# A change to a kernel

A Trainium2 kernel in Tile for eight cores. Each change is traced through the code before it is run; then its result is given, and at the end why.

## The inputs

From the reference program:

~~~python
kernel_name = 'mk_audio_tower_d1_tok_audfeat1024_r4_6f4d16'
~~~

The reference program's inputs, by name, type and shape, before any split over the cores:

~~~text
x: bfloat16 [8, 750, 256]
L0_tok_conv_w: bfloat16 [256, 256, 2]
L0_tok_conv_b: bfloat16 [256]
L0_tok_ln_gamma: bfloat16 [256]
L0_tok_ln_beta: bfloat16 [256]
L0_attn_Wq: bfloat16 [1024, 256]
L0_attn_Wk: bfloat16 [256, 256]
L0_attn_Wv: bfloat16 [256, 256]
L0_attn_Wo: bfloat16 [256, 1024]
L0_ffn_wg1: bfloat16 [256, 64]
L0_ffn_bg1: bfloat16 [64]
L0_ffn_wg2: bfloat16 [64, 8]
L0_ffn_w_in: bfloat16 [8, 256, 512]
L0_ffn_w_out: bfloat16 [8, 512, 256]
~~~

## The kernel

This version passes the check below.

~~~python
import concourse.bass as bass
from concourse import mybir
F32 = mybir.dt.float32
BF16 = mybir.dt.bfloat16
F16 = mybir.dt.float16
ACT = mybir.ActivationFunctionType
ALU = mybir.AluOpType
AX = mybir.AxisListType
NT = 3
L = 750
S = 375
D = 256
NE = 8
EPS = 1e-5
LAST = S - 2 * 128
def input_shard_spec():
    return {"x": (("core_a", "core_b", "hbm"), None, None)}
def kernel(tc, ins, outs):
    nc = tc.nc
    pe, dve, act, pool, sp = nc.tensor, nc.vector, nc.scalar, nc.gpsimd, nc.sync
    out = outs[0]
    with (
        tc.tile_pool(name="const", bufs=1) as const,
        tc.tile_pool(name="wk", bufs=2) as wk,
        tc.tile_pool(name="att", bufs=3) as att,
        tc.tile_pool(name="psS", bufs=2, space=bass.MemoryType.PSUM) as psS,
        tc.tile_pool(name="psT", bufs=2, space=bass.MemoryType.PSUM) as psT,
        tc.tile_pool(name="psM", bufs=2, space=bass.MemoryType.PSUM) as psM,
    ):
        def ct(shape, dt, name):
            return const.tile(shape, dt, name=name)
        x_sb = ct([128, NT, 512], BF16, "x_sb")
        dve.memset(x_sb[:, 2, :], 0.0)
        xv = ins["x"].rearrange("a (t k) c -> (a t) (k c)", k=2)
        sp.dma_start(out=x_sb[:, 0, :], in_=xv[0:128])
        cw_sb = ct([128, 2, 512], BF16, "cw_sb")
        act.dma_start(out=cw_sb[:], in_=ins["L0_tok_conv_w"].rearrange("(h p) i k -> p h (i k)", p=128))
        sp.dma_start(out=x_sb[:, 1, :], in_=xv[128:256])
        sp.dma_start(out=x_sb[0:LAST, 2, :], in_=xv[256:S])
        gam = ct([128, D], BF16, "gam")
        bet = ct([128, D], BF16, "bet")
        cb = ct([128, D], BF16, "cb")
        pool.dma_start(out=cb[:], in_=ins["L0_tok_conv_b"][:].partition_broadcast(128))
        pool.dma_start(out=gam[:], in_=ins["L0_tok_ln_gamma"][:].partition_broadcast(128))
        pool.dma_start(out=bet[:], in_=ins["L0_tok_ln_beta"][:].partition_broadcast(128))
        wq_sb = ct([128, 8, D], BF16, "wq_sb")
        wqv = ins["L0_attn_Wq"].rearrange("(x u j d) c -> u x d j c", x=2, u=2, j=4, d=64)
        for u in range(2):
            for xx in range(2):
                act.dma_start(out=wq_sb[u * 64:(u + 1) * 64, xx * 4:(xx + 1) * 4, :], in_=wqv[u, xx])
        wk_sb = ct([128, 2, D], BF16, "wk_sb")
        act.dma_start(out=wk_sb[:], in_=ins["L0_attn_Wk"].rearrange("(h p) c -> p h c", p=128))
        wv_sb = ct([128, 2, D], BF16, "wv_sb")
        act.dma_start(out=wv_sb[:], in_=ins["L0_attn_Wv"].rearrange("(h p) c -> p h c", p=128))
        wo_sb = ct([128, 2, 1024], BF16, "wo_sb")
        sp.dma_start(out=wo_sb[:], in_=ins["L0_attn_Wo"].rearrange("(h p) c -> p h c", p=128))
        wg1 = ct([128, 2, 64], BF16, "wg1")
        sp.dma_start(out=wg1[:], in_=ins["L0_ffn_wg1"].rearrange("(k p) g -> p k g", p=128))
        bg1b = ct([64, 1], BF16, "bg1b")
        sp.dma_start(out=bg1b[:], in_=ins["L0_ffn_bg1"].rearrange("(g o) -> g o", o=1))
        wg2b = ct([64, NE], BF16, "wg2b")
        sp.dma_start(out=wg2b[:], in_=ins["L0_ffn_wg2"][:, :])
        win = ct([128, NE, 2, 512], BF16, "win")
        wout = ct([128, NE, 4, D], BF16, "wout")
        for e in range(NE):
            sp.dma_start(out=win[:, e], in_=ins["L0_ffn_w_in"][e].rearrange("(k p) f -> p k f", p=128))
            sp.dma_start(out=wout[:, e], in_=ins["L0_ffn_w_out"][e].rearrange("(f p) d -> p f d", p=128))
        idb = ct([128, 128], BF16, "idb")
        idh = ct([128, 128], F16, "idh")
        cmask = ct([128, 128], F16, "cmask")
        emask = ct([128, 128], F16, "emask")
        for t in (idb, idh):
            dve.memset(t[:], 0.0)
            pool.affine_select(out=t[:], in_=t[:], compare_op=ALU.not_equal, fill=1.0, base=0,
                               pattern=[[-1, 128]], channel_multiplier=1)
        dve.memset(cmask[:], 0.0)
        pool.affine_select(out=cmask[:], in_=cmask[:], compare_op=ALU.is_ge, fill=-100.0, base=0,
                           pattern=[[-1, 128]], channel_multiplier=1)
        dve.memset(emask[:], 0.0)
        pool.affine_select(out=emask[:], in_=emask[:], compare_op=ALU.is_gt, fill=-100.0, base=0,
                           pattern=[[1, 128]], channel_multiplier=-1)
        nhalf = ct([128, 1], F32, "nhalf")
        dve.memset(nhalf[:], -0.5)
        econ = ct([128, NE], F32, "econ")
        dve.memset(econ[:], 2.718281828459045)
        bg1 = ct([64, 1], F32, "bg1")
        pool.tensor_copy(out=bg1[:], in_=bg1b[:])
        wg2 = ct([64, NE], F32, "wg2")
        pool.tensor_copy(out=wg2[:], in_=wg2b[:])
        def transposes(blocks, dst, copy):
            pt = psT.tile([128, 8, 128], BF16, name="pt")
            for k, b in enumerate(blocks):
                pe.transpose(pt[:, k, :], b, idb[:])
            copy(out=dst, in_=pt[:, 0:len(blocks), :])
        cwT = ct([128, 4, D], BF16, "cwT")
        cwv = cw_sb[:].rearrange("p h (i k) -> p h k i", k=2)
        transposes([cwv[:, h, j // 2, (j % 2) * 128:(j % 2 + 1) * 128] for j in range(4) for h in range(2)],
                   cwT[:].rearrange("p j (h o) -> p (j h) o", h=2), dve.tensor_copy)
        xT = ct([128, 4, NT, 128], BF16, "xT")
        xs = ct([128, NT, D], F32, "xs")
        h_sb = ct([128, NT, D], F32, "h_sb")
        xnT = ct([128, 2, NT, 128], BF16, "xnT")
        def rstd_of(mv, name):
            ve = wk.tile([128, 1], F32, name=name + "v")
            pool.tensor_scalar(out=ve[:], in0=mv[:, 1:2], scalar1=EPS, scalar2=None, op0=ALU.add)
            r = wk.tile([128, 1], F32, name=name + "r")
            pool.tensor_tensor(out=r[:], in0=ve[:], in1=nhalf[:], op=ALU.pow)
            return r
        def norm(src, dst, name):
            st = wk.tile([128, 6], F32, name=name + "st")
            dve.bn_stats(out=st[:], in_=src)
            mv = wk.tile([128, 2], F32, name=name + "mv")
            dve.bn_aggr(out=mv[:], in_=st[:])
            r = rstd_of(mv, name)
            dve.tensor_scalar(out=dst, in0=src, scalar1=mv[:, 0:1], scalar2=r[:], op0=ALU.subtract, op1=ALU.mult)
        for i in range(NT):
            transposes([x_sb[:, i, j * 128:(j + 1) * 128] for j in range(4)], xT[:, :, i, :], act.copy)
            pool.tensor_tensor(out=xs[:, i, :], in0=x_sb[:, i, 0:256], in1=x_sb[:, i, 256:512], op=ALU.add)
            dve.scalar_tensor_tensor(out=xs[:, i, :], in0=xs[:, i, :], scalar=0.5, in1=cb[:], op0=ALU.mult, op1=ALU.add)
            ps = psM.tile([128, 512], F32, name="m")
            for j in range(4):
                pe.matmul(ps[:, 0:D], lhsT=xT[:, j, i, :], rhs=cwT[:, j, :], start=(j == 0), stop=(j == 3))
            y = wk.tile([128, D], F32, name="y")
            dve.tensor_tensor(out=y[:], in0=ps[:, 0:D], in1=xs[:, i, :], op=ALU.add)
            yn = wk.tile([128, D], F32, name="yn")
            norm(y[:], yn[:], "n0")
            dve.tensor_tensor(out=yn[:], in0=yn[:], in1=gam[:], op=ALU.mult)
            dve.tensor_tensor(out=h_sb[:, i, :], in0=yn[:], in1=bet[:], op=ALU.add)
            xn = wk.tile([128, D], BF16, name="xn")
            norm(h_sb[:, i, :], xn[:], "n1")
            transposes([xn[:, 0:128], xn[:, 128:256]], xnT[:, :, i, :], act.copy)
        wqT = ct([128, 2, 8, 128], BF16, "wqT")
        for kc in range(2):
            transposes([wq_sb[:, m, kc * 128:(kc + 1) * 128] for m in range(8)], wqT[:, kc], dve.tensor_copy)
        wkvT = ct([128, 2, 512], BF16, "wkvT")
        transposes([w[:, hh, kc * 128:(kc + 1) * 128] for kc in range(2) for w in (wk_sb, wv_sb) for hh in range(2)],
                   wkvT[:].rearrange("p k (m c) -> p (k m) c", m=4), dve.tensor_copy)
        woT = ct([128, 8, D], BF16, "woT")
        for ch in range(2):
            transposes([wo_sb[:, ch, m * 128:(m + 1) * 128] for m in range(8)],
                       woT[:, :, ch * 128:(ch + 1) * 128], dve.tensor_copy)
        QT = ct([128, 8, NT, 128], BF16, "QT")
        KT = ct([128, 2, NT, 128], BF16, "KT")
        V = ct([128, NT, 4, 65], BF16, "V")
        dve.memset(V[:], 1.0)
        xa = xnT[:].rearrange("p k t n -> p k (t n)")
        for xx in range(2):
            ps = psM.tile([128, 512], F32, name="m")
            for kc in range(2):
                pe.matmul(ps[:, 0:384], lhsT=wkvT[:, kc, xx * 128:(xx + 1) * 128], rhs=xa[:, kc, :], start=(kc == 0), stop=(kc == 1))
            dve.tensor_copy(out=KT[:, xx].rearrange("p t n -> p (t n)"), in_=ps[:, 0:384])
        for i in range(NT):
            ps = psM.tile([128, 512], F32, name="m")
            for kc in range(2):
                pe.matmul(ps[:, 0:D], lhsT=xnT[:, kc, i, :], rhs=wkvT[:, kc, 256:512], start=(kc == 0), stop=(kc == 1))
            dve.tensor_copy(out=V[:, i, :, 0:64], in_=ps[:, 0:D].rearrange("p (g d) -> p g d", g=4))
        for m in range(8):
            ps = psM.tile([128, 512], F32, name="m")
            for kc in range(2):
                pe.matmul(ps[:, 0:384], lhsT=wqT[:, kc, m, :], rhs=xa[:, kc, :], start=(kc == 0), stop=(kc == 1))
            (act.copy if m % 2 else dve.tensor_copy)(out=QT[:, m].rearrange("p t n -> p (t n)"), in_=ps[:, 0:384])
        SC = 1.0 / 8.0 / 30.0
        O_sb = [ct([128, 16, 64], BF16, "O%d" % i) for i in range(NT)]
        def attention(i):
            K = (i + 1) * 128
            nj = 4 >> i
            if i == 2:
                nj = 1
            nh = 2 * nj
            KA = KT[:].rearrange("p x t n -> p x (t n)")
            for xx in range(2):
                for j0 in range(0, 4, nj):
                    s = psS.tile([128, 2, 512], F32, name="s")
                    for jj in range(nj):
                        for u in range(2):
                            pe.matmul(s[:, u, jj * K:(jj + 1) * K],
                                      lhsT=QT[u * 64:(u + 1) * 64, xx * 4 + j0 + jj, i, :],
                                      rhs=KA[u * 64:(u + 1) * 64, xx, 0:K], start=True, stop=True)
                    t = att.tile([128, nh, K], F16, name="t%d" % i)
                    tu = t[:].rearrange("p (u j) k -> p u (j k)", u=2)
                    act.activation(out=tu, in_=s[:, :, 0:nj * K], func=ACT.Tanh, scale=SC)
                    pool.tensor_tensor(out=t[:, :, K - 128:K], in0=t[:, :, K - 128:K],
                                       in1=cmask[:].unsqueeze(1).to_broadcast([128, nh, 128]), op=ALU.add)
                    if i == 2:
                        pool.tensor_tensor(out=t[:, :, 0:128], in0=t[:, :, 0:128],
                                           in1=emask[:].unsqueeze(1).to_broadcast([128, nh, 128]), op=ALU.add)
                    f1 = att.tile([128, nh, K // 2], F16, name="f1%d" % i)
                    dve.tensor_tensor(out=f1[:], in0=t[:, :, 0:K // 2], in1=t[:, :, K // 2:K], op=ALU.max)
                    f2 = att.tile([128, nh, K // 4], F16, name="f2%d" % i)
                    dve.tensor_tensor(out=f2[:], in0=f1[:, :, 0:K // 4], in1=f1[:, :, K // 4:K // 2], op=ALU.max)
                    mx = att.tile([128, nh], F32, name="mx%d" % i)
                    dve.tensor_reduce(out=mx[:], in_=f2[:], axis=AX.X, op=ALU.max)
                    nm = att.tile([128, nh], F32, name="nm%d" % i)
                    dve.tensor_scalar(out=nm[:], in0=mx[:], scalar1=-30.0, scalar2=None, op0=ALU.mult)
                    p = att.tile([128, nh, K], F16, name="p%d" % i)
                    for hh in range(nh):
                        act.activation(out=p[:, hh, :], in_=t[:, hh, :], func=ACT.Exp, scale=30.0, bias=nm[:, hh:hh + 1])
                    nb = i + 1
                    pt = psT.tile([128, 8, 128], F16, name="pt")
                    for hh in range(nh):
                        for b in range(nb):
                            pe.transpose(pt[:, hh * nb + b, :], p[:, hh, b * 128:(b + 1) * 128], idh[:])
                    pT = att.tile([128, 8, 128], F16, name="pT")
                    dve.tensor_copy(out=pT[:, 0:nh * nb, :], in_=pt[:, 0:nh * nb, :])
                    for u in range(2):
                        o = psM.tile([128, 512], F32, name="m")
                        ov = o[:, 0:nj * 65].rearrange("p (j d) -> p j d", j=nj)
                        for jj in range(nj):
                            hh = u * nj + jj
                            for b in range(nb):
                                pe.matmul(ov[:, jj, :], lhsT=pT[:, hh * nb + b, :], rhs=V[:, b, 2 * xx + u, :],
                                          start=(b == 0), stop=(b == nb - 1))
                        rc = att.tile([128, nj, 1], F32, name="rc%d" % i)
                        dve.reciprocal(out=rc[:], in_=ov[:, :, 64:65])
                        h0 = 4 * (2 * xx + u) + j0
                        dve.tensor_tensor(out=O_sb[i][:, h0:h0 + nj, :], in0=ov[:, :, 0:64],
                                          in1=rc[:].to_broadcast([128, nj, 64]), op=ALU.mult)
        h2 = ct([128, NT, D], F32, "h2")
        x2T = ct([128, NT, 2, 128], BF16, "x2T")
        gates = ct([128, NT, NE], F32, "gates")
        def project(i):
            of = O_sb[i][:].rearrange("p h d -> p (h d)")
            oT = wk.tile([128, 8, 128], BF16, name="oT")
            transposes([of[:, m * 128:(m + 1) * 128] for m in range(8)], oT[:], dve.tensor_copy)
            ps = psM.tile([128, 512], F32, name="m")
            for m in range(8):
                pe.matmul(ps[:, 0:D], lhsT=oT[:, m, :], rhs=woT[:, m, :], start=(m == 0), stop=(m == 7))
            dve.tensor_tensor(out=h2[:, i, :], in0=ps[:, 0:D], in1=h_sb[:, i, :], op=ALU.add)
            xn2 = wk.tile([128, D], BF16, name="xn2")
            norm(h2[:, i, :], xn2[:], "n2")
            transposes([xn2[:, 0:128], xn2[:, 128:256]], x2T[:, i], dve.tensor_copy)
        def route(i):
            ps = psM.tile([128, 512], F32, name="m")
            for kc in range(2):
                pe.matmul(ps[0:64, 0:128], lhsT=wg1[:, kc, :], rhs=x2T[:, i, kc, :], start=(kc == 0), stop=(kc == 1))
            gT = wk.tile([64, 128], F32, name="gT")
            act.activation(out=gT[:], in_=ps[0:64, 0:128], func=ACT.Gelu, bias=bg1[:], scale=1.0)
            lp = psM.tile([128, 512], F32, name="m")
            pe.matmul(lp[:, 0:NE], lhsT=gT[:], rhs=wg2[:], start=True, stop=True)
            lg = wk.tile([128, NE], F32, name="lg")
            dve.tensor_copy(out=lg[:], in_=lp[:, 0:NE])
            mx = wk.tile([128, 8], F32, name="mx8")
            dve.max(out=mx[:], in_=lg[:])
            dl = wk.tile([128, NE], F32, name="dl")
            dve.tensor_scalar(out=dl[:], in0=lg[:], scalar1=mx[:, 0:1], scalar2=None, op0=ALU.subtract)
            ex = wk.tile([128, NE], F32, name="ex")
            pool.tensor_tensor(out=ex[:], in0=econ[:], in1=dl[:], op=ALU.pow)
            sm = wk.tile([128, 1], F32, name="sm")
            dve.tensor_reduce(out=sm[:], in_=ex[:], axis=AX.X, op=ALU.add)
            rs = wk.tile([128, 1], F32, name="rs")
            dve.reciprocal(out=rs[:], in_=sm[:])
            sel = wk.tile([128, NE], F32, name="sel")
            dve.tensor_scalar(out=sel[:], in0=lg[:], scalar1=mx[:, 1:2], scalar2=rs[:], op0=ALU.is_ge, op1=ALU.mult)
            dve.tensor_tensor(out=gates[:, i, :], in0=ex[:], in1=sel[:], op=ALU.mult)
        ob = [ct([128, D], BF16, "ob%d" % i) for i in range(NT)]
        def moe(i):
            acc = h2[:, i, :]
            for e0 in range(0, NE, 2):
                hp = psS.tile([128, 2, 512], F32, name="s")
                for ee in range(2):
                    for f in range(4):
                        for kc in range(2):
                            pe.matmul(hp[:, ee, f * 128:(f + 1) * 128], lhsT=win[:, e0 + ee, kc, f * 128:(f + 1) * 128],
                                      rhs=x2T[:, i, kc, :], start=(kc == 0), stop=(kc == 1))
                hT = att.tile([128, 2, 4, 128], BF16, name="hT")
                act.activation(out=hT[:].rearrange("p e f n -> p e (f n)"), in_=hp[:], func=ACT.Gelu)
                op = psM.tile([128, 512], F32, name="m")
                for ee in range(2):
                    for f in range(4):
                        pe.matmul(op[:, ee * D:(ee + 1) * D], lhsT=hT[:, ee, f, :], rhs=wout[:, e0 + ee, f, :],
                                  start=(f == 0), stop=(f == 3))
                for ee in range(2):
                    e = e0 + ee
                    if e == NE - 1:
                        dst = ob[i][:]
                    else:
                        nacc = wk.tile([128, D], F32, name="acc")
                        dst = nacc[:]
                    dve.scalar_tensor_tensor(out=dst, in0=op[:, ee * D:(ee + 1) * D], scalar=gates[:, i, e:e + 1],
                                             in1=acc, op0=ALU.mult, op1=ALU.add)
                    acc = dst
        ev = [ct([128, 8, D], BF16, "ev%d" % i) for i in range(NT)]
        for i in range(NT):
            attention(i)
            project(i)
        with tc.collective(replica_groups=[list(range(8))], shared_outs=[e[:] for e in ev], sems=NT) as cc:
            for i in range(NT):
                route(i)
                moe(i)
                inc = cc.remote_dma_broadcast_einops(ev[i][:], ob[i][:], remote_sem=cc.sems[i], repeat="R p f -> S p R f")
                cc.wait_inc(cc.sems[i], inc, acquire=[ev[i][:]])
                n = 128 if i < 2 else LAST
                sp.dma_start(out=out[:, i * 128:i * 128 + n, :].rearrange("r p f -> p r f"), in_=ev[i][0:n])
~~~

## The check

Each version is built for the chip and then run in the instruction-level simulator with its race detector on. The run must end, and the outputs must be finite and agree with the reference within bounds. A version can fail by a data race, a semaphore race, a deadlock, NaN or inf, wrong values, a read of memory that it has not written, or a refusal by the build. The simulator fills memory that was never written with NaN and refuses most reads of bytes that still belong to an earlier tile. Tile gives a tile its slot at its first write; tiles of one tag take their slots in the order in which the code first writes them, while other ready work may be reordered; a deadlock over slots is found when the kernel is built.

## Change 1, to the kernel above

~~~diff
--- before.py
+++ after.py
@@ -21,203 +21,221 @@
     out = outs[0]
     with (
         tc.tile_pool(name="const", bufs=1) as const,
-        tc.tile_pool(name="wk", bufs=2) as wk,
-        tc.tile_pool(name="att", bufs=3) as att,
+        tc.tile_pool(name="wk", bufs=3) as wk,
+        tc.tile_pool(name="att", bufs=4) as att,
         tc.tile_pool(name="psS", bufs=2, space=bass.MemoryType.PSUM) as psS,
         tc.tile_pool(name="psT", bufs=2, space=bass.MemoryType.PSUM) as psT,
         tc.tile_pool(name="psM", bufs=2, space=bass.MemoryType.PSUM) as psM,
     ):
         def ct(shape, dt, name):
             return const.tile(shape, dt, name=name)
+        idb = ct([128, 128], BF16, "idb")
+        idl = ct([128, 128], BF16, "idl")
+        idh = ct([128, 128], F16, "idh")
+        for t, v in ((idb, 1.0), (idl, 0.5), (idh, 1.0)):
+            dve.memset(t[:], 0.0)
+            pool.affine_select(out=t[:], in_=t[:], compare_op=ALU.not_equal, fill=v, base=0,
+                               pattern=[[-1, 128]], channel_multiplier=1)
         x_sb = ct([128, NT, 512], BF16, "x_sb")
+        cw_sb = ct([128, 2, 512], BF16, "cw_sb")
+        cb0 = ct([128, D], BF16, "cb0")
+        on0 = ct([128, 128], BF16, "on0")
         dve.memset(x_sb[:, 2, :], 0.0)
-        xv = ins["x"].rearrange("a (t k) c -> (a t) (k c)", k=2)
-        sp.dma_start(out=x_sb[:, 0, :], in_=xv[0:128])
-        cw_sb = ct([128, 2, 512], BF16, "cw_sb")
-        act.dma_start(out=cw_sb[:], in_=ins["L0_tok_conv_w"].rearrange("(h p) i k -> p h (i k)", p=128))
-        sp.dma_start(out=x_sb[:, 1, :], in_=xv[128:256])
-        sp.dma_start(out=x_sb[0:LAST, 2, :], in_=xv[256:S])
-        gam = ct([128, D], BF16, "gam")
-        bet = ct([128, D], BF16, "bet")
-        cb = ct([128, D], BF16, "cb")
-        pool.dma_start(out=cb[:], in_=ins["L0_tok_conv_b"][:].partition_broadcast(128))
-        pool.dma_start(out=gam[:], in_=ins["L0_tok_ln_gamma"][:].partition_broadcast(128))
-        pool.dma_start(out=bet[:], in_=ins["L0_tok_ln_beta"][:].partition_broadcast(128))
-        wq_sb = ct([128, 8, D], BF16, "wq_sb")
-        wqv = ins["L0_attn_Wq"].rearrange("(x u j d) c -> u x d j c", x=2, u=2, j=4, d=64)
-        for u in range(2):
-            for xx in range(2):
-                act.dma_start(out=wq_sb[u * 64:(u + 1) * 64, xx * 4:(xx + 1) * 4, :], in_=wqv[u, xx])
-        wk_sb = ct([128, 2, D], BF16, "wk_sb")
-        act.dma_start(out=wk_sb[:], in_=ins["L0_attn_Wk"].rearrange("(h p) c -> p h c", p=128))
-        wv_sb = ct([128, 2, D], BF16, "wv_sb")
-        act.dma_start(out=wv_sb[:], in_=ins["L0_attn_Wv"].rearrange("(h p) c -> p h c", p=128))
-        wo_sb = ct([128, 2, 1024], BF16, "wo_sb")
-        sp.dma_start(out=wo_sb[:], in_=ins["L0_attn_Wo"].rearrange("(h p) c -> p h c", p=128))
-        wg1 = ct([128, 2, 64], BF16, "wg1")
-        sp.dma_start(out=wg1[:], in_=ins["L0_ffn_wg1"].rearrange("(k p) g -> p k g", p=128))
-        bg1b = ct([64, 1], BF16, "bg1b")
-        sp.dma_start(out=bg1b[:], in_=ins["L0_ffn_bg1"].rearrange("(g o) -> g o", o=1))
-        wg2b = ct([64, NE], BF16, "wg2b")
-        sp.dma_start(out=wg2b[:], in_=ins["L0_ffn_wg2"][:, :])
-        win = ct([128, NE, 2, 512], BF16, "win")
-        wout = ct([128, NE, 4, D], BF16, "wout")
-        for e in range(NE):
-            sp.dma_start(out=win[:, e], in_=ins["L0_ffn_w_in"][e].rearrange("(k p) f -> p k f", p=128))
-            sp.dma_start(out=wout[:, e], in_=ins["L0_ffn_w_out"][e].rearrange("(f p) d -> p f d", p=128))
-        idb = ct([128, 128], BF16, "idb")
-        idh = ct([128, 128], F16, "idh")
-        cmask = ct([128, 128], F16, "cmask")
-        emask = ct([128, 128], F16, "emask")
-        for t in (idb, idh):
-            dve.memset(t[:], 0.0)
-            pool.affine_select(out=t[:], in_=t[:], compare_op=ALU.not_equal, fill=1.0, base=0,
-                               pattern=[[-1, 128]], channel_multiplier=1)
-        dve.memset(cmask[:], 0.0)
-        pool.affine_select(out=cmask[:], in_=cmask[:], compare_op=ALU.is_ge, fill=-100.0, base=0,
-                           pattern=[[-1, 128]], channel_multiplier=1)
-        dve.memset(emask[:], 0.0)
-        pool.affine_select(out=emask[:], in_=emask[:], compare_op=ALU.is_gt, fill=-100.0, base=0,
-                           pattern=[[1, 128]], channel_multiplier=-1)
+        dve.memset(cb0[:], 0.0)
+        dve.memset(on0[:], 1.0)
         nhalf = ct([128, 1], F32, "nhalf")
         dve.memset(nhalf[:], -0.5)
         econ = ct([128, NE], F32, "econ")
         dve.memset(econ[:], 2.718281828459045)
+        xv = ins["x"].rearrange("a (t k) c -> (a t) (k c)", k=2)
+        gam = ct([128, D], BF16, "gam")
+        bet = ct([128, D], BF16, "bet")
+        wq_sb = ct([128, 8, D], BF16, "wq_sb")
+        wk_sb = ct([128, 2, D], BF16, "wk_sb")
+        wv_sb = ct([128, 2, D], BF16, "wv_sb")
+        wo_sb = ct([128, 2, 1024], BF16, "wo_sb")
+        wg1 = ct([128, 2, 64], BF16, "wg1")
+        bg1b = ct([64, 1], BF16, "bg1b")
+        wg2b = ct([64, NE], BF16, "wg2b")
+        win = ct([128, NE, 2, 512], BF16, "win")
+        wout = ct([128, NE, 4, D], BF16, "wout")
+        sp.dma_start(out=x_sb[:, 0, :], in_=xv[0:128])
+        act.dma_start(out=cw_sb[:], in_=ins["L0_tok_conv_w"].rearrange("(h p) i k -> p h (i k)", p=128))
+        sp.dma_start(out=x_sb[:, 1, :], in_=xv[128:256])
+        sp.dma_start(out=x_sb[0:LAST, 2, :], in_=xv[256:S])
+        act.dma_start(out=cb0[0:1, :], in_=ins["L0_tok_conv_b"].rearrange("(a c) -> a c", a=1))
+        sp.dma_start(out=wq_sb[:], in_=ins["L0_attn_Wq"].rearrange("(m p) c -> p m c", p=128))
+        sp.dma_start(out=gam[:], in_=ins["L0_tok_ln_gamma"][:].partition_broadcast(128))
+        sp.dma_start(out=bet[:], in_=ins["L0_tok_ln_beta"][:].partition_broadcast(128))
+        sp.dma_start(out=wk_sb[:], in_=ins["L0_attn_Wk"].rearrange("(h p) c -> p h c", p=128))
+        sp.dma_start(out=wv_sb[:], in_=ins["L0_attn_Wv"].rearrange("(h p) c -> p h c", p=128))
+        sp.dma_start(out=wo_sb[:], in_=ins["L0_attn_Wo"].rearrange("(h p) c -> p h c", p=128))
+        sp.dma_start(out=wg1[:], in_=ins["L0_ffn_wg1"].rearrange("(k p) g -> p k g", p=128))
+        sp.dma_start(out=bg1b[:], in_=ins["L0_ffn_bg1"].rearrange("(g o) -> g o", o=1))
+        sp.dma_start(out=wg2b[:], in_=ins["L0_ffn_wg2"][:, :])
+        for e in range(0, NE, 2):
+            for ee in range(2):
+                sp.dma_start(out=win[:, e + ee], in_=ins["L0_ffn_w_in"][e + ee].rearrange("(k p) f -> p k f", p=128))
+            for ee in range(2):
+                sp.dma_start(out=wout[:, e + ee], in_=ins["L0_ffn_w_out"][e + ee].rearrange("(f p) d -> p f d", p=128))
         bg1 = ct([64, 1], F32, "bg1")
-        pool.tensor_copy(out=bg1[:], in_=bg1b[:])
         wg2 = ct([64, NE], F32, "wg2")
-        pool.tensor_copy(out=wg2[:], in_=wg2b[:])
-        def transposes(blocks, dst, copy):
+        def transposes(blocks, dst, copy, dt=BF16, ident=None):
             pt = psT.tile([128, 8, 128], BF16, name="pt")
             for k, b in enumerate(blocks):
                 pe.transpose(pt[:, k, :], b, idb[:])
             copy(out=dst, in_=pt[:, 0:len(blocks), :])
         cwT = ct([128, 4, D], BF16, "cwT")
         cwv = cw_sb[:].rearrange("p h (i k) -> p h k i", k=2)
+        xT = ct([128, NT, 4, 128], BF16, "xT")
+        h_sb = ct([128, NT, D], F32, "h_sb")
+        xnT = ct([128, NT, 2, 128], BF16, "xnT")
+        def xpose_x(i, copy):
+            transposes([x_sb[:, i, j * 128:(j + 1) * 128] for j in range(4)], xT[:, i], copy)
+        xpose_x(0, dve.tensor_copy)
         transposes([cwv[:, h, j // 2, (j % 2) * 128:(j % 2 + 1) * 128] for j in range(4) for h in range(2)],
                    cwT[:].rearrange("p j (h o) -> p (j h) o", h=2), dve.tensor_copy)
-        xT = ct([128, 4, NT, 128], BF16, "xT")
-        xs = ct([128, NT, D], F32, "xs")
-        h_sb = ct([128, NT, D], F32, "h_sb")
-        xnT = ct([128, 2, NT, 128], BF16, "xnT")
-        def rstd_of(mv, name):
+        xpose_x(1, act.copy)
+        xpose_x(2, act.copy)
+        def stats(src, name):
+            st = wk.tile([128, 6], F32, name=name + "st")
+            dve.bn_stats(out=st[:], in_=src)
+            mv = wk.tile([128, 2], F32, name=name + "mv")
+            dve.bn_aggr(out=mv[:], in_=st[:])
             ve = wk.tile([128, 1], F32, name=name + "v")
             pool.tensor_scalar(out=ve[:], in0=mv[:, 1:2], scalar1=EPS, scalar2=None, op0=ALU.add)
             r = wk.tile([128, 1], F32, name=name + "r")
             pool.tensor_tensor(out=r[:], in0=ve[:], in1=nhalf[:], op=ALU.pow)
-            return r
-        def norm(src, dst, name):
-            st = wk.tile([128, 6], F32, name=name + "st")
-            dve.bn_stats(out=st[:], in_=src)
-            mv = wk.tile([128, 2], F32, name=name + "mv")
-            dve.bn_aggr(out=mv[:], in_=st[:])
-            r = rstd_of(mv, name)
-            dve.tensor_scalar(out=dst, in0=src, scalar1=mv[:, 0:1], scalar2=r[:], op0=ALU.subtract, op1=ALU.mult)
-        for i in range(NT):
-            transposes([x_sb[:, i, j * 128:(j + 1) * 128] for j in range(4)], xT[:, :, i, :], act.copy)
-            pool.tensor_tensor(out=xs[:, i, :], in0=x_sb[:, i, 0:256], in1=x_sb[:, i, 256:512], op=ALU.add)
-            dve.scalar_tensor_tensor(out=xs[:, i, :], in0=xs[:, i, :], scalar=0.5, in1=cb[:], op0=ALU.mult, op1=ALU.add)
+            return mv, r
+        def conv(i):
             ps = psM.tile([128, 512], F32, name="m")
             for j in range(4):
-                pe.matmul(ps[:, 0:D], lhsT=xT[:, j, i, :], rhs=cwT[:, j, :], start=(j == 0), stop=(j == 3))
-            y = wk.tile([128, D], F32, name="y")
-            dve.tensor_tensor(out=y[:], in0=ps[:, 0:D], in1=xs[:, i, :], op=ALU.add)
-            yn = wk.tile([128, D], F32, name="yn")
-            norm(y[:], yn[:], "n0")
-            dve.tensor_tensor(out=yn[:], in0=yn[:], in1=gam[:], op=ALU.mult)
-            dve.tensor_tensor(out=h_sb[:, i, :], in0=yn[:], in1=bet[:], op=ALU.add)
-            xn = wk.tile([128, D], BF16, name="xn")
-            norm(h_sb[:, i, :], xn[:], "n1")
-            transposes([xn[:, 0:128], xn[:, 128:256]], xnT[:, :, i, :], act.copy)
-        wqT = ct([128, 2, 8, 128], BF16, "wqT")
-        for kc in range(2):
-            transposes([wq_sb[:, m, kc * 128:(kc + 1) * 128] for m in range(8)], wqT[:, kc], dve.tensor_copy)
-        wkvT = ct([128, 2, 512], BF16, "wkvT")
-        transposes([w[:, hh, kc * 128:(kc + 1) * 128] for kc in range(2) for w in (wk_sb, wv_sb) for hh in range(2)],
-                   wkvT[:].rearrange("p k (m c) -> p (k m) c", m=4), dve.tensor_copy)
-        woT = ct([128, 8, D], BF16, "woT")
-        for ch in range(2):
-            transposes([wo_sb[:, ch, m * 128:(m + 1) * 128] for m in range(8)],
-                       woT[:, :, ch * 128:(ch + 1) * 128], dve.tensor_copy)
-        QT = ct([128, 8, NT, 128], BF16, "QT")
+                pe.matmul(ps[:, 0:D], lhsT=xT[:, i, j, :], rhs=cwT[:, j, :], start=(j == 0), stop=False)
+            pe.matmul(ps[:, 0:D], lhsT=on0[:], rhs=cb0[:], start=False, stop=False)
+            for j in range(4):
+                pe.matmul(ps[:, (j % 2) * 128:(j % 2 + 1) * 128], lhsT=xT[:, i, j, :], rhs=idl[:], start=False, stop=(j == 3))
+            return ps
+        def ln_front(i, ps):
+            mv, r = stats(ps[:, 0:D], "n0")
+            a = wk.tile([128, D], F32, name="a")
+            dve.scalar_tensor_tensor(out=a[:], in0=ps[:, 0:D], scalar=mv[:, 0:1], in1=gam[:], op0=ALU.subtract, op1=ALU.mult)
+            dve.scalar_tensor_tensor(out=h_sb[:, i, :], in0=a[:], scalar=r[:], in1=bet[:], op0=ALU.mult, op1=ALU.add)
+        def ln_apply(src, name, dst):
+            mv, r = stats(src, name)
+            dve.tensor_scalar(out=dst, in0=src, scalar1=mv[:, 0:1], scalar2=r[:], op0=ALU.subtract, op1=ALU.mult)
+        QT = ct([128, NT, 8, 128], BF16, "QT")
         KT = ct([128, 2, NT, 128], BF16, "KT")
         V = ct([128, NT, 4, 65], BF16, "V")
-        dve.memset(V[:], 1.0)
-        xa = xnT[:].rearrange("p k t n -> p k (t n)")
-        for xx in range(2):
+        pool.memset(V[:, :, :, 64:65], 1.0)
+        pool.tensor_copy(out=bg1[:], in_=bg1b[:])
+        pool.tensor_copy(out=wg2[:], in_=wg2b[:])
+        wqT = ct([128, 2, 1024], BF16, "wqT")
+        wkvT = ct([128, 2, 512], BF16, "wkvT")
+        woT = ct([128, 8, D], BF16, "woT")
+        def front_b(i):
+            xn = wk.tile([128, D], BF16, name="xn")
+            ln_apply(h_sb[:, i, :], "n1", xn[:])
+            transposes([xn[:, 0:128], xn[:, 128:256]], xnT[:, i], dve.tensor_copy)
+        def qkv(i):
             ps = psM.tile([128, 512], F32, name="m")
+            for xx in range(2):
+                for kc in range(2):
+                    pe.matmul(ps[:, xx * 128:(xx + 1) * 128], lhsT=wkvT[:, kc, xx * 128:(xx + 1) * 128], rhs=xnT[:, i, kc, :],
+                              start=(kc == 0), stop=(kc == 1))
             for kc in range(2):
-                pe.matmul(ps[:, 0:384], lhsT=wkvT[:, kc, xx * 128:(xx + 1) * 128], rhs=xa[:, kc, :], start=(kc == 0), stop=(kc == 1))
-            dve.tensor_copy(out=KT[:, xx].rearrange("p t n -> p (t n)"), in_=ps[:, 0:384])
-        for i in range(NT):
-            ps = psM.tile([128, 512], F32, name="m")
-            for kc in range(2):
-                pe.matmul(ps[:, 0:D], lhsT=xnT[:, kc, i, :], rhs=wkvT[:, kc, 256:512], start=(kc == 0), stop=(kc == 1))
-            dve.tensor_copy(out=V[:, i, :, 0:64], in_=ps[:, 0:D].rearrange("p (g d) -> p g d", g=4))
-        for m in range(8):
-            ps = psM.tile([128, 512], F32, name="m")
-            for kc in range(2):
-                pe.matmul(ps[:, 0:384], lhsT=wqT[:, kc, m, :], rhs=xa[:, kc, :], start=(kc == 0), stop=(kc == 1))
-            (act.copy if m % 2 else dve.tensor_copy)(out=QT[:, m].rearrange("p t n -> p (t n)"), in_=ps[:, 0:384])
+                pe.matmul(ps[:, 256:512], lhsT=xnT[:, i, kc, :], rhs=wkvT[:, kc, 256:512], start=(kc == 0), stop=(kc == 1))
+            dve.tensor_copy(out=KT[:, :, i, :], in_=ps[:, 0:256].rearrange("p (x n) -> p x n", x=2))
+            dve.tensor_copy(out=V[:, i, :, 0:64], in_=ps[:, 256:512].rearrange("p (g d) -> p g d", g=4))
+            qs = psS.tile([128, 2, 512], F32, name="s")
+            for m in range(8):
+                xx, j = divmod(m, 4)
+                for kc in range(2):
+                    lw = wqT[:, kc, xx * 512:(xx + 1) * 512].rearrange("c (u j d) -> c u j d", u=2, j=4)[:, :, j, :]
+                    pe.matmul(qs[:, xx, j * 128:(j + 1) * 128], lhsT=lw, rhs=xnT[:, i, kc, :], start=(kc == 0), stop=(kc == 1))
+            qv = qs[:].rearrange("p x (j n) -> p x j n", j=4)
+            act.copy(out=QT[:, i, 0:4, :], in_=qv[:, 0])
+            (act.copy if i == 0 else dve.tensor_copy)(out=QT[:, i, 4:8, :], in_=qv[:, 1])
+        pss = [conv(0), conv(1)]
+        ln_front(0, pss[0])
+        pss.append(conv(2))
+        for kc in range(2):
+            transposes([wq_sb[:, m, kc * 128:(kc + 1) * 128] for m in range(8)],
+                       wqT[:, kc, :].rearrange("c (m o) -> c m o", m=8), act.copy)
+        transposes([w[:, hh, kc * 128:(kc + 1) * 128] for kc in range(2) for w in (wk_sb, wv_sb) for hh in range(2)],
+                   wkvT[:].rearrange("p k (m c) -> p (k m) c", m=4), act.copy)
+        front_b(0)
+        ln_front(1, pss[1])
+        ln_front(2, pss[2])
+        qkv(0)
+        front_b(1)
+        front_b(2)
         SC = 1.0 / 8.0 / 30.0
         O_sb = [ct([128, 16, 64], BF16, "O%d" % i) for i in range(NT)]
-        def attention(i):
+        KA = KT[:].rearrange("p x t n -> p x (t n)")
+        NJ = (4, 2, 1)
+        def stage_a(u):
+            i, xx, j0 = u
             K = (i + 1) * 128
-            nj = 4 >> i
+            nj = NJ[i]
+            nh = 2 * nj
+            s = psS.tile([128, 2, 512], F32, name="s")
+            for jj in range(nj):
+                for v in range(2):
+                    pe.matmul(s[:, v, jj * K:(jj + 1) * K], lhsT=QT[v * 64:(v + 1) * 64, i, xx * 4 + j0 + jj, :],
+                              rhs=KA[v * 64:(v + 1) * 64, xx, 0:K], start=True, stop=True)
+            t = att.tile([128, nh, K], F16, name="t%d" % i)
+            act.activation(out=t[:].rearrange("p (u j) k -> p u (j k)", u=2), in_=s[:, :, 0:nj * K], func=ACT.Tanh, scale=SC)
+            pool.affine_select(out=t[:, :, K - 128:K], in_=t[:, :, K - 128:K], compare_op=ALU.is_ge, fill=-100.0, base=0,
+                               pattern=[[0, nh], [-1, 128]], channel_multiplier=1)
             if i == 2:
-                nj = 1
+                pool.affine_select(out=t[:, :, 0:128], in_=t[:, :, 0:128], compare_op=ALU.is_gt, fill=-100.0, base=0,
+                                   pattern=[[0, nh], [1, 128]], channel_multiplier=-1)
+            f1 = att.tile([128, nh, K // 2], F16, name="f1%d" % i)
+            dve.tensor_tensor(out=f1[:], in0=t[:, :, 0:K // 2], in1=t[:, :, K // 2:K], op=ALU.max)
+            f2 = att.tile([128, nh, K // 4], F16, name="f2%d" % i)
+            dve.tensor_tensor(out=f2[:], in0=f1[:, :, 0:K // 4], in1=f1[:, :, K // 4:K // 2], op=ALU.max)
+            mx = att.tile([128, nh], F32, name="mx%d" % i)
+            dve.tensor_reduce(out=mx[:], in_=f2[:], axis=AX.X, op=ALU.max)
+            nm = att.tile([128, nh], F32, name="nm%d" % i)
+            dve.tensor_scalar(out=nm[:], in0=mx[:], scalar1=-30.0, scalar2=None, op0=ALU.mult)
+            return t, nm
+        def stage_b(u, t, nm):
+            i, xx, j0 = u
+            K = (i + 1) * 128
+            nj = NJ[i]
             nh = 2 * nj
-            KA = KT[:].rearrange("p x t n -> p x (t n)")
-            for xx in range(2):
-                for j0 in range(0, 4, nj):
-                    s = psS.tile([128, 2, 512], F32, name="s")
-                    for jj in range(nj):
-                        for u in range(2):
-                            pe.matmul(s[:, u, jj * K:(jj + 1) * K],
-                                      lhsT=QT[u * 64:(u + 1) * 64, xx * 4 + j0 + jj, i, :],
-                                      rhs=KA[u * 64:(u + 1) * 64, xx, 0:K], start=True, stop=True)
-                    t = att.tile([128, nh, K], F16, name="t%d" % i)
-                    tu = t[:].rearrange("p (u j) k -> p u (j k)", u=2)
-                    act.activation(out=tu, in_=s[:, :, 0:nj * K], func=ACT.Tanh, scale=SC)
-                    pool.tensor_tensor(out=t[:, :, K - 128:K], in0=t[:, :, K - 128:K],
-                                       in1=cmask[:].unsqueeze(1).to_broadcast([128, nh, 128]), op=ALU.add)
-                    if i == 2:
-                        pool.tensor_tensor(out=t[:, :, 0:128], in0=t[:, :, 0:128],
-                                           in1=emask[:].unsqueeze(1).to_broadcast([128, nh, 128]), op=ALU.add)
-                    f1 = att.tile([128, nh, K // 2], F16, name="f1%d" % i)
-                    dve.tensor_tensor(out=f1[:], in0=t[:, :, 0:K // 2], in1=t[:, :, K // 2:K], op=ALU.max)
-                    f2 = att.tile([128, nh, K // 4], F16, name="f2%d" % i)
-                    dve.tensor_tensor(out=f2[:], in0=f1[:, :, 0:K // 4], in1=f1[:, :, K // 4:K // 2], op=ALU.max)
-                    mx = att.tile([128, nh], F32, name="mx%d" % i)
-                    dve.tensor_reduce(out=mx[:], in_=f2[:], axis=AX.X, op=ALU.max)
-                    nm = att.tile([128, nh], F32, name="nm%d" % i)
-                    dve.tensor_scalar(out=nm[:], in0=mx[:], scalar1=-30.0, scalar2=None, op0=ALU.mult)
-                    p = att.tile([128, nh, K], F16, name="p%d" % i)
-                    for hh in range(nh):
-                        act.activation(out=p[:, hh, :], in_=t[:, hh, :], func=ACT.Exp, scale=30.0, bias=nm[:, hh:hh + 1])
-                    nb = i + 1
-                    pt = psT.tile([128, 8, 128], F16, name="pt")
-                    for hh in range(nh):
-                        for b in range(nb):
-                            pe.transpose(pt[:, hh * nb + b, :], p[:, hh, b * 128:(b + 1) * 128], idh[:])
-                    pT = att.tile([128, 8, 128], F16, name="pT")
-                    dve.tensor_copy(out=pT[:, 0:nh * nb, :], in_=pt[:, 0:nh * nb, :])
-                    for u in range(2):
-                        o = psM.tile([128, 512], F32, name="m")
-                        ov = o[:, 0:nj * 65].rearrange("p (j d) -> p j d", j=nj)
-                        for jj in range(nj):
-                            hh = u * nj + jj
-                            for b in range(nb):
-                                pe.matmul(ov[:, jj, :], lhsT=pT[:, hh * nb + b, :], rhs=V[:, b, 2 * xx + u, :],
-                                          start=(b == 0), stop=(b == nb - 1))
-                        rc = att.tile([128, nj, 1], F32, name="rc%d" % i)
-                        dve.reciprocal(out=rc[:], in_=ov[:, :, 64:65])
-                        h0 = 4 * (2 * xx + u) + j0
-                        dve.tensor_tensor(out=O_sb[i][:, h0:h0 + nj, :], in0=ov[:, :, 0:64],
-                                          in1=rc[:].to_broadcast([128, nj, 64]), op=ALU.mult)
+            nb = i + 1
+            p = att.tile([128, nh, K], F16, name="p%d" % i)
+            for hh in range(nh):
+                act.activation(out=p[:, hh, :], in_=t[:, hh, :], func=ACT.Exp, scale=30.0, bias=nm[:, hh:hh + 1])
+            pt = psT.tile([128, 8, 128], F16, name="pt")
+            for hh in range(nh):
+                for b in range(nb):
+                    pe.transpose(pt[:, hh * nb + b, :], p[:, hh, b * 128:(b + 1) * 128], idh[:])
+            pT = att.tile([128, 8, 128], F16, name="pT")
+            dve.tensor_copy(out=pT[:, 0:nh * nb, :], in_=pt[:, 0:nh * nb, :])
+            og = O_sb[i][:].rearrange("p (x u j) d -> p x u j d", x=2, u=2)
+            for v0, nv in (((0, 1), (1, 1)) if i == 0 else ((0, 2),)):
+                o = psM.tile([128, 512], F32, name="m")
+                n = nv * nj
+                ov = o[:, 0:n * 65].rearrange("p (h d) -> p h d", h=n)
+                for q in range(n):
+                    hh = v0 * nj + q
+                    for b in range(nb):
+                        pe.matmul(ov[:, q, :], lhsT=pT[:, hh * nb + b, :], rhs=V[:, b, 2 * xx + hh // nj, :],
+                                  start=(b == 0), stop=(b == nb - 1))
+                rc = att.tile([128, n, 1], F32, name="rc%d" % i)
+                dve.reciprocal(out=rc[:], in_=ov[:, :, 64:65])
+                dve.tensor_tensor(out=og[:, xx, v0:v0 + nv, j0:j0 + nj, :],
+                                  in0=ov[:, :, 0:64].rearrange("p (u j) d -> p u j d", u=nv),
+                                  in1=rc[:].rearrange("p (u j) o -> p u j o", u=nv).to_broadcast([128, nv, nj, 64]), op=ALU.mult)
         h2 = ct([128, NT, D], F32, "h2")
         x2T = ct([128, NT, 2, 128], BF16, "x2T")
         gates = ct([128, NT, NE], F32, "gates")
+        def wo_prep():
+            for ch in range(2):
+                transposes([wo_sb[:, ch, m * 128:(m + 1) * 128] for m in range(8)],
+                           woT[:, :, ch * 128:(ch + 1) * 128], dve.tensor_copy)
         def project(i):
             of = O_sb[i][:].rearrange("p h d -> p (h d)")
             oT = wk.tile([128, 8, 128], BF16, name="oT")
@@ -227,7 +245,7 @@
                 pe.matmul(ps[:, 0:D], lhsT=oT[:, m, :], rhs=woT[:, m, :], start=(m == 0), stop=(m == 7))
             dve.tensor_tensor(out=h2[:, i, :], in0=ps[:, 0:D], in1=h_sb[:, i, :], op=ALU.add)
             xn2 = wk.tile([128, D], BF16, name="xn2")
-            norm(h2[:, i, :], xn2[:], "n2")
+            ln_apply(h2[:, i, :], "n2", xn2[:])
             transposes([xn2[:, 0:128], xn2[:, 128:256]], x2T[:, i], dve.tensor_copy)
         def route(i):
             ps = psM.tile([128, 512], F32, name="m")
@@ -280,14 +298,42 @@
                                              in1=acc, op0=ALU.mult, op1=ALU.add)
                     acc = dst
         ev = [ct([128, 8, D], BF16, "ev%d" % i) for i in range(NT)]
-        for i in range(NT):
-            attention(i)
-            project(i)
-        with tc.collective(replica_groups=[list(range(8))], shared_outs=[e[:] for e in ev], sems=NT) as cc:
-            for i in range(NT):
-                route(i)
-                moe(i)
-                inc = cc.remote_dma_broadcast_einops(ev[i][:], ob[i][:], remote_sem=cc.sems[i], repeat="R p f -> S p R f")
-                cc.wait_inc(cc.sems[i], inc, acquire=[ev[i][:]])
-                n = 128 if i < 2 else LAST
-                sp.dma_start(out=out[:, i * 128:i * 128 + n, :].rearrange("r p f -> p r f"), in_=ev[i][0:n])
+        def send(cc, i):
+            inc = cc.remote_dma_broadcast_einops(ev[i][:], ob[i][:], remote_sem=cc.sems[i], repeat="R p f -> S p R f")
+            cc.wait_inc(cc.sems[i], inc, acquire=[ev[i][:]])
+            n = 128 if i < 2 else LAST
+            sp.dma_start(out=out[:, i * 128:i * 128 + n, :].rearrange("r p f -> p r f"), in_=ev[i][0:n])
+        units = {i: [(i, xx, j0) for xx in range(2) for j0 in range(0, 4, NJ[i])] for i in range(NT)}
+        pend = []
+        def push(us, depth=1):
+            for u in us:
+                pend.append((u, stage_a(u)))
+                while len(pend) > depth:
+                    v, st = pend.pop(0)
+                    stage_b(v, *st)
+        with (
+            tc.manual_schedule(engines={mybir.EngineType.Activation}),
+            tc.collective(replica_groups=[list(range(8))], shared_outs=[e[:] for e in ev], sems=NT) as cc,
+        ):
+            push(units[0])
+            qkv(1)
+            qkv(2)
+            push(units[2][:2])
+            wo_prep()
+            project(0)
+            push(units[2][2:6])
+            route(0)
+            moe(0)
+            push(units[2][6:])
+            push(units[1][:2])
+            send(cc, 0)
+            project(2)
+            push(units[1][2:])
+            push([], 0)
+            route(2)
+            moe(2)
+            send(cc, 2)
+            project(1)
+            route(1)
+            moe(1)
+            send(cc, 1)
~~~

### Trace

1. Hunks in order.
 - Pools: `wk` goes to 3 bufs and `att` to 4.
 - Constants: new `idl`, `cb0` and `on0`. `cmask`, `emask`, `cb` and `xs` are gone.
 - Loads: reordered, mostly on sp. `wq_sb` is now loaded as plain `(m p)` rows.
 - Front: `xT`, `xnT` and `QT` get new layouts. The conv bias and the residual become matmuls into the same `m` bank. `stats`, `ln_front` and `ln_apply` replace `norm`. K, V and Q are made per tile in `qkv(i)`.
 - Attention: split into `stage_a` and `stage_b`. Masks become `affine_select` on `t`. Output groups are merged for i = 1, 2.
 - `project`: now calls `ln_apply`.
 - Tail: `send`, `units`, `pend`, `push`, a manual schedule for Activation, and tile order 0, 2, 1.

2. Space. The `att` tiles come to about 17 KiB per buffer, so about 69 KiB at four. `wk` is about 6 KiB, so 18 KiB at three. The const tiles are near 103 KiB, led by `win` 16, `wout` 16 and `ev` 12. The total is near 190 KiB against about 208 KiB usable, so it fits. PSUM: `s` is 4 KiB x 2 = 4 banks, `pt` 2 banks, `m` 2 banks, which makes 8.

3. Do the conv sums still match? `on0` is all ones. `cb0` is zeroed and then row 0 is loaded, so `lhsT=on0[:], rhs=cb0[:]` adds the bias once to every row. For the residual, j = 0, 1, 2, 3 go to columns 0:128, 128:256, 0:128, 128:256 with a 0.5 diagonal. That is 0.5 times the sum of the two halves, as `xs` was. Only j = 0 of the first loop has `start=True`. It covers columns 0:256 and sets their bits, so the later matmuls add. Columns 0:128 never see `stop=True`, but the Trainium skill's PSUM page says the last flag has no observable effect on hardware. Values hold.

4. Are there enough `m` slots at the front? `conv(0)` and `conv(1)` take both. `ln_front(0, pss[0])` reads slot 0 to the end before `conv(2)` writes it. `qkv(0)` writes the next `m` after `ln_front(1)` and `ln_front(2)` in code order. No tile is held by a later need, so this closes.

5. Layer norm: `a = (ps - mean) * gam`, then `a * r + bet`. This is the old product in another order. Each scalar_tensor_tensor has one PSUM tensor and one SBUF tensor, within the one-PSUM-input rule.

6. Is the Wq reordering right? Row (x u j d) sits at x*512 + u*256 + j*64 + d in `wqT`. The view `"c (u j d) -> c u j d"` with `[:, :, j, :]` yields 2 x 64 columns, so output partition u*64 + d. `QT[:, i, xx*4+j]` therefore holds what the old `QT[:, m, i]` held. `lhsT` is a three-dim pattern of 128 columns whose partition is still dim 0. Nothing printed refuses it.

7. In `qkv`, groups share a bank: K for xx = 0, then K for xx = 1, then V at 256:512. Each group ends before the next `start=True`, and clearing bits leaves data in place. `qs` uses bank xx and four groups in sequence, likewise. `V[:, :, :, 64:65]` is set to 1 by pool, and 0:64 is written per tile. Every column of V that is used is written.

8. Masks. Row p, column k: the first select keeps p - k >= 0, and the second keeps k - p > 0 in the oldest block. The rest becomes -100, and a row's own diagonal stays. The conditions match the old `cmask` and `emask`. Both run on pool over SBUF, which is legal.

9. `stage_b` indices. For i = 1, n = 4 and hh = 0..3, with V group `2 * xx + hh // nj`. `og[:, xx, 0:2, j0:j0+2, :]` receives (u, j) in order. For i = 0, two passes of four heads. For i = 2, n = 2. All destinations are right, provided every unit reaches `stage_b`.

10. Does every unit reach it? `units` has 2 entries for i = 0, 4 for i = 1 and 8 for i = 2. `push(units[0])`: the first unit leaves `pend` at 1; the second makes it 2, and `stage_b` runs on (0,0,0). (0,1,0) stays. `push(units[2][:2])` finishes (0,1,0) and (2,0,0), so `project(0)` finds O0 complete. `push(units[2][2:6])` leaves the sixth pending. `push(units[2][6:])` leaves the eighth, which the first trip of `push(units[1][:2])` finishes. After that push, (1,0,2) is pending, and `project(2)` finds O2 complete.

11. The end of the list. `push(units[1][2:])` handles (1,1,0), finishing (1,0,2), then (1,1,2), finishing (1,1,0). `pend` holds (1,1,2). Next is `push([], 0)`. Is the drain loop outside the for? The lines are `for u in us:`, then one level in, `pend.append((u, stage_a(u)))` and `while len(pend) > depth:`. The while is in the for's body. With `us` empty the body runs zero times, so depth 0 is never tested. No later `push` follows, so `stage_b` for (1,1,2) is never emitted.

12. What is missing? That call would write `og[:, 1, 0:2, 2:4, :]` of O1, heads 8 + 4u + 2 and 8 + 4u + 3: 10, 11, 14, 15. No other line writes them, and O1 is a const tile with no memset. `project(1)` then transposes `of[:, m * 128:(m + 1) * 128]` for m = 0..7. m = 5 covers heads 10, 11 and m = 7 covers heads 14, 15. Those bytes were never written on any schedule.

13. Remaining places, briefly. `route`, `moe` and `send` for 0 and 2 use finished data. Sems are per tile, so order 0, 2, 1 does not mix them. The Activation code order needs nothing produced later in the code, and at most two units' `t` tiles live at once against four slots. No cycle shows. What the manual schedule checks is not printed.

14. Weighing. The missing drain is certain and independent of timing. PE reads heads 10, 11 of O1 in `project(1)`: those bytes were never written and hold the simulator's NaN. NaN would follow from that same read. The forecast is a read of never-written memory, with NaN as the alternative label for the same event.

Verdict before the run: it reads memory that it has not written, or goes out of bounds (chance of passing: 3 in 100).

### Result

The version was refused by the build.

~~~text
AssertionError: matmul: the stationary operand (lhsT) lowers to [[2048, 128], [256, 2], [1, 64]], which must be a [K, M] pattern with exactly one free dimension (got 3 dims including the partition dim); slice or rearrange lhsT so its free dims merge (the compiler back end: "RHS AP can only have one free dimension")
~~~

## Trying a fix

The message shows a stationary operand of 128 partitions at pitch 2048, then free dims [256, 2] and [1, 64], where one free dim is required. That is `lw` in `qkv`: after `[:, :, j, :]`, u steps 256 and d steps 1 over 64, so they cannot merge. The plain `(m p)` load left `wqT` in (x u j d) order; step 6 found the columns right but missed this limit. A repair needs (x j u d) order before the matmul. The PSUM evacuation can place it there, keeping the plain load and whole 128-column matmuls. Other printed `lhsT` operands have one free dim. Steps 11 and 12 hold as well: `push([], 0)` drains nothing, so the pending unit is drained explicitly.

~~~diff
--- before.py
+++ after.py
@@ -133,4 +133,11 @@
         wkvT = ct([128, 2, 512], BF16, "wkvT")
         woT = ct([128, 8, D], BF16, "woT")
+        def wq_copy(out, in_):
+            src = in_.rearrange("c m o -> c (m o)")
+            for x in range(2):
+                dv = out[:, x * 512:(x + 1) * 512].rearrange("c (j u d) -> c u j d", j=4, u=2)
+                for u in range(2):
+                    r0 = x * 512 + u * 256
+                    act.copy(out=dv[:, u], in_=src[:, r0:r0 + 256].rearrange("c (j d) -> c j d", j=4))
         def front_b(i):
             xn = wk.tile([128, D], BF16, name="xn")
@@ -151,5 +158,5 @@
                 xx, j = divmod(m, 4)
                 for kc in range(2):
-                    lw = wqT[:, kc, xx * 512:(xx + 1) * 512].rearrange("c (u j d) -> c u j d", u=2, j=4)[:, :, j, :]
+                    lw = wqT[:, kc, m * 128:(m + 1) * 128]
                     pe.matmul(qs[:, xx, j * 128:(j + 1) * 128], lhsT=lw, rhs=xnT[:, i, kc, :], start=(kc == 0), stop=(kc == 1))
             qv = qs[:].rearrange("p x (j n) -> p x j n", j=4)
@@ -161,5 +168,5 @@
         for kc in range(2):
             transposes([wq_sb[:, m, kc * 128:(kc + 1) * 128] for m in range(8)],
-                       wqT[:, kc, :].rearrange("c (m o) -> c m o", m=8), act.copy)
+                       wqT[:, kc, :], wq_copy)
         transposes([w[:, hh, kc * 128:(kc + 1) * 128] for kc in range(2) for w in (wk_sb, wv_sb) for hh in range(2)],
                    wkvT[:].rearrange("p k (m c) -> p (k m) c", m=4), act.copy)
@@ -330,5 +337,7 @@
             project(2)
             push(units[1][2:])
-            push([], 0)
+            while pend:
+                v, st = pend.pop(0)
+                stage_b(v, *st)
             route(2)
             moe(2)
~~~

Each `lw` becomes 128 adjacent columns, still ordered u then d, so the build takes it and Q keeps its values. Four copies of 256 columns cover all 1024 per kc, with two free dims on each side. The drain runs `stage_b` for (1,1,2) before `project(1)`, filling heads 10, 11, 14 and 15. No space is added. The risks left are the conv columns that see no `stop=True` of their own and the manual schedule. Chance of passing: 72 in 100.

The patched version passed the check.

The patched version builds and passes in the simulator; it was not run on a chip. It cures the split operand and keeps the plain load and 128-column matmuls, at the price of four smaller Activation copies per `kc`. "A repair needs (x j u d) order before the matmul" is too strong: two matmuls of 64 columns each, one per u, would also leave one free dim. The drain loop fills the missing heads, but no run tested it alone.

## Why change 1 failed

The rule that decides the case comes from the message: a stationary operand must have exactly one free dimension, so the free dims of a view of it must merge into one. Before the change `wqv` reordered the rows of Wq in its DMAs, so `lhsT=wqT[:, kc, m, :]` was already one contiguous run with its columns in (u d) order. The build stops at the first call, `qkv(0)`.

On a chip. The build refuses this version, so no program exists and nothing reaches a chip.

The trace in hindsight. Step 6 is the error. It wrote that `lhsT` "is a three-dim pattern of 128 columns" and closed with "Nothing printed refuses it", so the absence of a rule served as proof. The shape was read correctly; the legality of two unmergeable free dims on a stationary operand was not settled. The printed code gave a warning: in the kernel before the change each `lhsT` has one contiguous free run, and this change brings the first split one.

Steps 10 to 12 hold as a second fault, which lay behind the refusal and was never met by a run. The patched version removes it with `while pend:` in place of `push([], 0)`. Step 14 ranked that fault first because step 6 had closed the build refusal.

Two smaller slips change no conclusion. Step 2 undercounts `att`: with both `pT` and `hT` its tiles come to about 19 KiB per buffer, near 78 KiB at four, so the total is near 199 KiB, which still fits. Step 5 says that each scalar_tensor_tensor has one PSUM tensor, but the second reads `a` and `bet`, both in SBUF, which the one-PSUM-input rule also allows.

To carry over. When a change moves a reordering from a load into a matmul's `lhsT` view, write out the view's step and count pairs: the free dims must merge into one.
